# A change to a kernel

A Trainium2 kernel in raw Bass. Each change is traced through the code before it is run; then its result is given, and at the end why.

## The inputs

From the reference program:

~~~python
kernel_name = 'mk_seq_postln_d2_jaxref_r8_1966e7'
~~~

The reference program's inputs, by name, type and shape:

~~~text
L0_attn_x: float32 [16, 256, 128]
L0_attn_wq: float32 [128, 128]
L0_attn_wk: float32 [128, 128]
L0_attn_wv: float32 [128, 128]
L0_attn_wo: float32 [128, 128]
L0_ffn_Wfc_s: float32 [128, 512]
L0_ffn_bfc_s: float32 [512]
L0_ffn_Wproj_s: float32 [512, 128]
L0_ffn_bproj_s: float32 [128]
L0_ffn_Wr: float32 [128, 8]
L0_ffn_Wfc: float32 [8, 128, 512]
L0_ffn_bfc: float32 [8, 512]
L0_ffn_Wproj: float32 [8, 512, 128]
L0_ffn_bproj: float32 [8, 128]
L1_attn_Wq: float32 [128, 1024]
L1_attn_bq: float32 [1024]
L1_attn_Wk: float32 [128, 1024]
L1_attn_bk: float32 [1024]
L1_attn_Wv: float32 [128, 1024]
L1_attn_bv: float32 [1024]
L1_attn_Wo: float32 [1024, 128]
L1_attn_bo: float32 [128]
L1_ffn_ln_gamma: float32 [128]
L1_ffn_ln_beta: float32 [128]
L1_ffn_fc1_q: int32 [128, 512]
L1_ffn_fc1_scales: float32 [1, 512]
L1_ffn_fc1_bias: float32 [512]
L1_ffn_fc2_q: int32 [512, 128]
L1_ffn_fc2_scales: float32 [4, 128]
L1_ffn_fc2_bias: float32 [128]
~~~

## The kernel

This version passes the check below. Parts that the changes do not touch are left out, as marked.

~~~python
from contextlib import ExitStack
import numpy as np
import concourse.bass as bass
from concourse import mybir
F32 = mybir.dt.float32
BF16 = mybir.dt.bfloat16
F16 = mybir.dt.float16
U32 = mybir.dt.uint32
F32R = mybir.dt.float32r
I32 = mybir.dt.int32
ALU = mybir.AluOpType
ACT = mybir.ActivationFunctionType
AX = mybir.AxisListType
P = 128
D = 128
B, S = 16, 256
N = B * S
NT = N // P
TPB = S // P
H0, DK0 = 16, 8
NS = 3
SLOTS = 6
KST = SLOTS * DK0
ROW = H0 * S
VW = 32
NE, HID = 8, 512
EXP = NE + 1
HC = HID // P
# ... lines 29 to 34 left out
UNITS = 12
# ... lines 36 to 45 left out
PER = ROUTED // CHUNKS
ARENA2 = -(-(6 * NT * NE + 9 * NT + NT * NE // 2 + 2 * NE * (NT + 1) + 4 * NE + 2 * NT * NE + 4 * ROUTED
             + TCOLS * 7 + 2 * TCOLS + NE * NT) // 64) * 64
class Batch:
    def __init__(self, quad, rem, of=4, total=B):
        self.quad, self.rem, self.of, self.total = quad, rem, of, total
    def plus(self, k):
        r = self.rem + k
        return Batch(self.quad + r // self.of, r % self.of, self.of, self.total)
    def count(self, per, k=0):
        return self.quad * (self.of * per) + (self.rem * per + k)
    def fixed(self):
        return isinstance(self.quad, int)
    def index(self):
        return self.of * self.quad + self.rem if self.fixed() else None
    def valid(self):
        return not self.fixed() or 0 <= self.index() < self.total
def over_blocks(eng, step, tail=True):
    step(0)
    with eng.Fori(1, NBLK) as n:
        step(n)
    if tail:
        step(NBLK)
def has(n):
    return not isinstance(n, int) or 0 <= n < NBLK
def wait(eng, sem, value):
    if not isinstance(value, int) or value > 0:
        eng.wait_ge(sem, value)
def over_sequences(eng, first, step, end=B + 1):
    for b in range(first, 2):
        step(Batch(b // 4, b % 4))
    loops = (B - 4) // 4
    with eng.Fori(0, loops) as i:
        for r in range(4):
            step(Batch(i, 2 + r).plus(0))
# ... lines 81 to 86 stand in the diff
    loops = (B - AHEAD - 2) // 4
    with eng.Fori(0, loops) as i:
        for r in range(4):
            step(Batch(i, 2 + r).plus(0))
    for b in range(2 + 4 * loops, B):
        step(Batch(b // 4, b % 4))
# ... lines 93 to 98 stand in the diff
    loops = (NBLK - 4) // 2
    with eng.Fori(0, loops) as i:
        for k in range(2, 4):
            step(Batch(i, 0, 2, NBLK).plus(k))
    for n in range(2 + 2 * loops, NBLK + 1):
        step(block4(n))
def block4(n):
    return Batch(n // 2, n % 2, 2, NBLK)
def expert(k):
    return (k + 1) % EXP
def build(nc, t):
    ctx = ExitStack()
    with ctx:
        def sb(name, shape, dt=F32):
            return ctx.enter_context(nc.sbuf_tensor(name, shape, dt))
        def sem(name):
            return ctx.enter_context(nc.semaphore(name))
        bank = [ctx.enter_context(nc.psum_tensor(f"bank{i}", [P, 512], F32)) for i in range(8)]
        X = sb("X", [P, NT, D])
        XT = sb("XT", [P, N])
        b1 = sb("b1", [P, EXP, HC])
        def part(s):
            return parts[:, s:2 * NS - s:2 * NS - 1 - 2 * s, :]
        wqkvf = sb("wqkvf", [P, 3 * H1 * DH1])
        wq, wk, wv = (wqkvf[:, i * H1 * DH1:(i + 1) * H1 * DH1] for i in range(3))
        brow = wqkvf[:, 0:BIAS // 2].bitcast(BF16)
        wo = sb("wo", [P, 8, D])
        bq = sb("bq", [P, 8])
        bk = sb("bk", [P, 8])
        bv = sb("bv", [P, H1 * DH1])
        bo = sb("bo", [P, D])
        lead = sb("lead", [P, 6 * D + 2 * S])
        a0 = lead[:, 0:6 * D].rearrange("p (k d) -> p k d", d=D)
        rope = lead[:, 6 * D:].rearrange("p (k t) -> p k t", k=2)
        yg = lead[:, 0:4 * TPB * D].rearrange("p (r k d) -> p r k d", r=2, d=D)
# ... lines 134 to 153 left out
        def carve(arena):
            at = [0]
            def piece(words, dt=F32):
                at[0] += words
                ap = arena[:, at[0] - words:at[0]]
                return ap if dt is F32 else ap.bitcast(dt)
# ... lines 160 to 214 left out
        beat = sb("beat", [P, UNITS + 1])
        xn = sb("xn", [P, TBK, D])
        with ExitStack() as stage1:
# ... lines 218 to 220 left out
            ET = sb1("ET", [P, UNITS, 512])
            w1 = sb1("w1", [P, EXP, HID])
        with ExitStack() as stage2:
# ... lines 224 to 227 left out
            w1_coarse = sb2("w1_coarse", [P, EXP, HID], F32R)
            xsT = sb2("xsT", [P, 2, 2, P], F32R)
            spare = sb2("spare", [P, 8192 + UNITS * 512 - ARENA2 - 2 * BLK - EXP * HID - 4 * P])
            w1_fine = sb2("w1_fine", [P, EXP, HID], F32R)
            w2 = sb2("w2", [P, EXP, HC, D])
        w1p = (w1_coarse, w1_fine)
        arenaA3 = sb("arenaA3", [P, 8192])
        ET3 = sb("ET3", [P, UNITS, 512])
# ... lines 236 to 246 left out
        before = piece2(NE * (NT + 1)).rearrange("p (e n) -> p e n", e=NE)
        fill, tend, tbase, sbase = (piece2(NE) for _ in range(4))
        more = piece2(NE * NT).rearrange("p (e n) -> p e n", e=NE)
        place = piece2(NT * NE).rearrange("p (n e) -> p n e", e=NE)
        slotf = piece2(ROUTED)
        part_i = piece2(ROUTED, I32)
        tile_f, lane_f = piece2(ROUTED), piece2(ROUTED)
        past = piece2(TCOLS * 7).rearrange("p (t e) -> p t e", e=7)
        tabf = piece2(TCOLS)
        iota_t, iota_l = moec[:, 0:TCOLS], moec[:, TCOLS:TCOLS + P]
        full = moec[:, TCOLS + P:TCOLS + P + NT]
        ident = moec[:, TCOLS + P + NT:TCOLS + P + 2 * NT]
        keepm = moec[:, TCOLS + P + 2 * NT:]
        pieceH = carve(arenaB)
        hidS = pieceH(2 * HC * BLK).rearrange("p (r c t) -> p r c t", r=2, c=HC)
        hidt = pieceH(2 * HID).rearrange("p (r n) -> p r n", r=2)
        hidT = pieceH(2 * HID).rearrange("p (r n) -> p r n", r=2)
        pieceS = carve(spare)
        at_tile = pieceS(ROUTED * TCOLS // 2, F16).rearrange("p (k t) -> p k t", k=ROUTED)
        xs = pieceS(4 * D).rearrange("p (r d) -> p r d", r=4)
        ys = pieceS(3 * D).rearrange("p (r d) -> p r d", r=3)
        at_lane = arenaC[:, :].bitcast(F16).rearrange("p (k t) -> p k t", k=ROUTED)
        QK = arenaA3[:, :].rearrange("p (r k c t) -> p r k c t", r=2, k=2, c=8)
        stack = arenaA[:, :].bitcast(BF16).rearrange("p (r k h t) -> p r k h t", r=4, k=2, h=8)
        piece4 = carve(arenaA3)
        hT = piece4(2 * BLK).rearrange("p (r t) -> p r t", r=2)
        yT = piece4(2 * HC * BLK).rearrange("p (r c t) -> p r c t", r=2, c=HC)
        xn2 = piece4(BLK).rearrange("p (t d) -> p t d", d=D)
        base4 = piece4(2 * BLK).rearrange("p (r t d) -> p r t d", r=2, d=D)
        yo = piece4(BLK).rearrange("p (t d) -> p t d", d=D)
        half_bias = piece4(D)
        scr = nc.dram_tensor("scr", (2, 2 * NS, DK0, H0, S), BF16).ap()
        maxscr = nc.dram_tensor("maxscr", (2, NS, H0, S), BF16).ap()
        bscr = nc.dram_tensor("bscr", (NS, BIAS), BF16).ap()
        x1 = nc.dram_tensor("x1", (N, D), F32).ap()
        y1 = nc.dram_tensor("y1", (TILES * P, D), F32).ap()
        a0_in = sem("a0_in")
# ... lines 284 to 290 stand in the diff
        w4_in = sem("w4_in")
        consts = sem("consts")
        proj_done = sem("proj_done")
        vp_done = sem("vp_done")
        rope_read = sem("rope_read")
        rope_step = sem("rope_step")
        part1 = sem("part1")
        part_step = sem("part_step")
        scr_out = sem("scr_out")
        stack_in = [sem(f"stack_in{i}") for i in range(4)]
        max_out = sem("max_out")
        max_in = [sem(f"max_in{i}") for i in range(4)]
        v_copied = sem("v_copied")
        max_ready = sem("max_ready")
        max_taken = sem("max_taken")
        nm_step = sem("nm_step")
        nmt_ready = sem("nmt_ready")
        nmt_copied = sem("nmt_copied")
        sc_ready = sem("sc_ready")
        exp_done = sem("exp_done")
        sel_done = sem("sel_done")
        av_ready = sem("av_ready")
        rden_done = sem("rden_done")
        att_done = sem("att_done")
        av_copied = sem("av_copied")
        avT_ready = sem("avT_ready")
        attT_ready = sem("attT_ready")
        attT_copied = sem("attT_copied")
        wo_ready = sem("wo_ready")
        ln_step = sem("ln_step")
        rstd_step = sem("rstd_step")
        xn_done = sem("xn_done")
        xn_kept = sem("xn_kept")
        xT_ready = sem("xT_ready")
        xT_copied = sem("xT_copied")
# ... lines 326 to 401 left out
        def _(sp):
            def load_block(now):
                b = now.plus(AHEAD + 2)
                if now.fixed() and now.index() < 0:
                    wait(sp, vp_done, b.index() - 3)
                else:
                    sp.wait_ge(sc_ready, now.count(UNITS, UNITS))
# ... lines 409 to 411 left out
                src = t["xT"][:, at:at + S] if b.fixed() else t["xT"][:, bass.ds(at, S)]
                sp.dma_start(xb[:, b.rem, :], src).then_inc(xb_in[b.rem], 16)
            sp.dma_start(a0[:, :, :], t["a0"]).then_inc(a0_in, 16)
            load_block(Batch(-2, 2))
            sp.dma_start(rope[:, :, :], t["rope"]).then_inc(rope_in, 16)
            load_block(Batch(-2, 3))
            for dst, name in ((wr, "wr"), (rank, "rank")):
                sp.dma_start(dst[:, :], t[name]).then_inc(wr_in, 16)
            sp.dma_start(brem[:, 0, :], t["ball"]).then_inc(wr_in, 16)
            for dst, name in ((identb, "identb"), (maskb, "maskb"), (identf, "identf")):
                sp.dma_start(dst[:, :], t[name]).then_inc(w_in, 16)
            for lo in (0, 64):
                sp.dma_start(stack[lo + KST:lo + KST + NS, :, 1, :, :].rearrange("p r h t -> p r (h t)"),
                             t["ones"]).then_inc(w_in, 16)
            def step(b):
                nxt, n = b.plus(1), b.plus(AHEAD)
                if nxt.valid():
                    slot = nxt.rem % 2
                    sp.wait_ge(nmt_copied, nxt.count(1, 1))
                    sp.dma_start(maxscr[slot].rearrange("s h t -> (s h) t"),
                                 nmt[0:NS * H0, slot, :]).then_inc(max_out, 16)
                    sp.wait_ge(max_out, nxt.count(16, 16))
                    for q in range(2):
                        row = 64 * q + KST
                        sp.dma_start(stack[row:row + NS, nxt.rem, 0, :, :].rearrange("p (g h) t -> p g (h t)", g=2),
                                     maxscr[slot].rearrange("s (g q h) t -> q s g (h t)", g=2, q=2)[q]
                                     ).then_inc(max_in[nxt.rem], 16)
                if n.valid():
                    slot = n.rem % 2
                    sp.wait_ge(part_step, n.count(3, 3))
                    sp.dma_start(scr[slot].rearrange("i d h t -> (d h) i t"), parts[:, :, :]).then_inc(scr_out, 16)
                    load_block(b)
                    sp.wait_ge(scr_out, n.count(16, 16))
                    for q in range(2):
                        row = 64 * q
                        for m in (3, 2, 1):
                            src = bass.AP(scr.tensor, slot * 2 * NS * DK0 * ROW + q * ROW // 2,
                                          [[ROW, m * DK0], [(2 * NS - m) * DK0 * ROW, 2], [1, ROW // 2]])
# ... lines 450 to 457 stand in the diff
            sp.dma_start(wo[:, :, :], t["wo"].rearrange("(c p) n -> p c n", p=P)).then_inc(w3_in, 16)
            for dst, name in ((bv, "bv"), (bo, "bo"), (fb2, "fb2")):
                sp.dma_start(dst[:, :], t[name].partition_broadcast(P)).then_inc(w3_in, 16)
            sp.dma_start(sumb[:, :, :], t["sumb"]).then_inc(bias_in, 16)
            sp.dma_start(moec[:, :], t["moec"]).then_inc(bias_in, 16)
            sp.wait_ge(bpart_step, 5)
            sp.dma_start(bscr.rearrange("s (p n) -> p s n", p=P), bparts[:, :, :]).then_inc(bscr_out, 16)
            sp.wait_ge(bscr_out, 16)
            sp.dma_start(brow[0:NS, :], bscr).then_inc(brow_in, 16)
            sp.wait_ge(xn_kept, B)
            for q in range(4):
                at = q * (NT // 4)
                sp.dma_start(x1.rearrange("(n p) d -> p n d", p=P)[:, at:at + NT // 4, :],
                             X[:, at:at + NT // 4, :]).then_inc(x1_out[q], 16)
            sp.wait_ge(idx_ready, 1)
            sp.dma_start(fq[:, 0, :], t["fc1_q"]).then_inc(fq_in, 16)
            sp.dma_start(fq[:, 1, :].rearrange("p (c n) -> p c n", c=HC),
                         t["fc2_q"].rearrange("(c p) n -> p c n", p=P)).then_inc(fq_in, 16)
            sp.dma_start(fs[:, 0, :], t["fc1_scales"].partition_broadcast(P)).then_inc(fq_in, 16)
            sp.dma_start(fs[:, 1, :], t["fc2_scales"].partition_broadcast(P)).then_inc(fq_in, 16)
            for k in range(TILES):
                sp.wait_ge(y_done, k + 1)
                sp.dma_start(y1[k * P:(k + 1) * P, :], ys[:, k % 3, :]).then_inc(y_out[k % 3], 16)
            sp.wait_ge(t_down, TILES)
            for dst, name in ((wq, "wq"), (wk, "wk"), (wv, "wv")):
                sp.dma_start(dst, t[name]).then_inc(w3_in, 16)
            sp.dma_start(spread, t["spread"]).then_inc(spread_in, 16)
            def store(n):
                if has(n):
                    sp.wait_ge(xo_done, n + 1)
                    out = t["out"].rearrange("(n p) d -> p n d", p=P)
                    out = out[:, n * TBK:(n + 1) * TBK, :] if isinstance(n, int) else out[:, bass.ds(n * TBK, TBK), :]
                    sp.dma_start(out, xn[:, :, :]).then_inc(out_done, 16)
            over_blocks(sp, store)
            sp.wait_ge(out_done, NBLK * 16)
        @block.tensor
        def _(pe):
            def head_rows(h, rows):
                g, r = divmod(h, HG)
                lo = 64 * (g % 2)
                return slice(lo, lo + rows), (g // 2) * HG + r
            def project(b):
                x = xb[:, b.rem, :]
                if b.fixed():
                    wait(pe, v_copied, b.count(1, -1))
                    wait(pe, rope_read, b.count(2, 0))
                pe.wait_ge(xb_in[b.rem], b.quad * 16 + 16)
                wait(pe, nmt_copied, b.count(1, -2))
                nc.tensor.matmul(bank[6][:, 0:S], a0[:, 0, :], x, start=True, stop=True)
                nc.tensor.matmul(bank[6][:, S:2 * S], a0[:, 1, :], x, start=True, stop=True).then_inc(proj_done, 1)
                wait(pe, attT_copied, b.count(1, -5))
                nc.tensor.matmul(bank[7][:, 0:S], a0[:, 2, :], x, start=True, stop=True)
                nc.tensor.matmul(bank[7][:, S:2 * S], a0[:, 3, :], x, start=True, stop=True).then_inc(proj_done, 1)
            def project_values(b):
                x = xb[:, b.rem, :]
                pe.wait_ge(rope_read, b.plus(1).count(2, 1) if b.plus(1).valid() else 2 * B)
                if not b.plus(1).valid():
                    pe.wait_ge(nmt_copied, b.count(1, -1))
                for i in range(TPB):
                    last = nc.tensor.matmul(bank[6][:, i * D:(i + 1) * D], x[:, i * P:(i + 1) * P], a0[:, 4, :],
# ... lines 518 to 528 stand in the diff
                    heads = range(4 * g, 4 * g + 4) if u == 0 else range(4 * g + 2 * u - 2, 4 * g + 2 * u)
                    pair.append(heads)
                keys = P if u == 0 else S
                q0 = 0 if u == 0 else P
# ... lines 533 to 548 stand in the diff
                    g, u = paired(2 * p + side)
                    heads = range(4 * g, 4 * g + 4) if u == 2 else range(4 * g + 2 * u, 4 * g + 2 * u + 2)
                    pair.append(heads)
                k0 = P if u == 2 else 0
                n_q = S - k0
                for n in range(len(heads)):
                    for side in range(2):
                        rows, hp = head_rows(pair[side][n], KST + NS)
                        last = nc.tensor.matmul(bank[side][:, n * n_q:(n + 1) * n_q],
                                                stack[rows, b.rem, 1, hp, k0:k0 + P], stack[rows, b.rem, 0, hp, k0:S],
                                                start=(n == 0), stop=True, skip_group_check=True)
                        if n == len(heads) - 1:
                            last.then_inc(sc_ready, 1)
            def weigh_values(b, g):
                pe.wait_ge(sel_done, b.count(UNITS, 6 * (g // 2) + 5 + g % 2))
                if g == 0:
                    pe.wait_ge(v_copied, b.count(1, 1))
                if g % 2 == 0:
                    wait(pe, av_copied, b.count(2, g // 2 - 1))
                out = bank[4 + g // 2][:, (g % 2) * S:(g % 2 + 1) * S]
                v = V0[:, b.rem]
                for r in range(HG):
                    h = HG * g + r
                    q = slice(VW * r, VW * (r + 1))
                    nc.tensor.matmul(out[q, :], v[:, 0, h, :], ET[:, 3 * g + r // 2, (r % 2) * S:(r % 2 + 1) * S],
                                     start=(g % 2 == 0), stop=False, skip_group_check=True)
                for r in range(HG):
                    h = HG * g + r
                    q = slice(VW * r, VW * (r + 1))
                    last = nc.tensor.matmul(out[q, P:S], v[:, 1, h, :], ET[:, 3 * g + 2, r * P:(r + 1) * P],
                                            start=False, stop=True, skip_group_check=True)
                last.then_inc(av_ready, 1)
            def transpose_values(b, a):
                pe.wait_ge(av_copied, b.count(2, a + 1))
                if a == 0:
# ... lines 584 to 594 left out
            def transpose_max(b):
                pe.wait_ge(nm_step, b.count(4, 4))
                wait(pe, ln_step, b.count(5, -14))
                if b.fixed():
                    wait(pe, v_copied, min(b.index() + 2, B))
# ... lines 600 to 625 left out
            def route(first, end):
                if first == 0:
                    pe.wait_ge(wr_in, 48)
                    pe.wait_ge(max_taken, B * UNITS)
                pe.wait_ge(xT_copied, -(-end // TPB))
                for i in range(first, end):
# ... lines 632 to 634 left out
            def step(b):
                now, nxt, nxt2, prev, prev2 = b, b.plus(1), b.plus(2), b.plus(-1), b.plus(-2)
                values, n = b.plus(AHEAD - 1), b.plus(AHEAD)
                for p in range(UNITS // 2):
# ... lines 639 to 669 left out
                    if b.fixed() and b.index() == B - 1:
                        early = NT - 4 * TPB
                        route(early * p // 6, early * (p + 1) // 6)
# ... lines 673 to 686 left out
            pe.wait_ge(exp_done, B * UNITS)
# ... lines 688 to 701 left out
            def shared_down(n):
# ... lines 703 to 706 left out
                for i in range(TBK):
# ... lines 708 to 710 left out
                    for c in range(HC):
                        last = nc.tensor.matmul(out, hidS[:, n % 2, c, i * P:(i + 1) * P], w2[:, NE, c, :],
# ... lines 713 to 732 left out
            def expert_up(k):
# ... lines 734 to 737 left out
                nc.tensor.matmul(out, ones_b[:, :], brow[:, bass.ds(e * HID, HID)], start=True, stop=False)
                for n, (v, u) in enumerate(PRODUCTS):
                    last = nc.tensor.matmul(out, xsT[:, k % 2, u, :],
                                            w1p[v][:, bass.ds(e, 1), :].rearrange("p o n -> p (o n)"),
# ... lines 742 to 750 left out
            def expert_down(k):
# ... lines 752 to 755 left out
                nc.tensor.matmul(out, ones_b[:, :], brow[:, bass.ds(e * D + NE * HID, D)], start=True, stop=False,
                                 skip_group_check=True)
                for c in range(HC):
                    last = nc.tensor.matmul(out, hidT[:, k % 2, c * P:(c + 1) * P],
                                            w2[:, bass.ds(e, 1), c, :].rearrange("p o d -> p (o d)"),
# ... lines 761 to 772 left out
            pe.wait_ge(w1_fined, EXP)
# ... lines 774 to 786 left out
            def transpose_sum(b):
                pe.wait_ge(c_xn, b.count(1, 1))
                if not b.fixed() or b.index() >= 2:
# ... lines 790 to 794 left out
            def project3(b, j):
# ... lines 796 to 810 left out
                else:
                    if b.fixed() and b.index() == 0 and j == 8:
# ... lines 813 to 818 left out
            def scores3(b, i):
                half, _, u, pairs = unit3(2 * i)
                pe.wait_ge(relu_done, b.count(16, 2 * pairs[-1] + 2))
                wait(pe, s3_taken, b.count(UNITS, 2 * i))
# ... lines 823 to 831 left out
            def weigh3(b, g):
                pe.wait_ge(s3_taken, b.count(UNITS, 6 * (g // 2) + 6))
# ... lines 834 to 836 left out
                wait(pe, c_copied, min(b.index() + (3 if g >= 2 else 2), B) if b.fixed() else b.count(1, 3 if g >= 2 else 2))
# ... lines 838 to 854 left out
            def spread3(b, v):
# ... lines 856 to 859 left out
                for i in range(2):
                    for part in range(2):
                        last = nc.tensor.matmul(bank[6 + v % 2][:, i * S:(i + 1) * S],
                                                spread_r[:, 2 * v + i, :], recs[:, part, :],
                                                start=(part == 0), stop=(part == 1))
# ... lines 865 to 872 left out
            def cosformer(b, beside={}):
                nxt, prev = b.plus(1), b.plus(-1)
                for i in range(UNITS // 2):
# ... lines 876 to 934 left out
            pe.wait_ge(s3_taken, UNITS * B)
            pe.wait_ge(att3_done, HG * (B - 1))
            pe.wait_ge(deq_step, 4)
            cosformer(Batch(B // 4, 0), {3: lambda: transpose4(block4(0)), 5: lambda: up4(block4(0))})
            transpose4(block4(1))
            pe.wait_ge(num_copied, HG * B)
            over_pairs(pe, ffn)
        @block.vector
        def _(dve):
            nc.vector.memset(V0[:, :, :, :, DK0 + 1:VW], 0.0)
            nc.vector.memset(V0[:, :, :, :, DK0:DK0 + 1], 1.0)
            nc.vector.memset(nmp[:, :, :, :], 0.0)
            nc.vector.memset(ones3[:, :, :], 0.0).then_inc(ones_step, 1)
            dve.wait_ge(ones_step, 1)
            for g in range(HG):
                nc.vector.memset(ones3[:, g, g:g + 1], 1.0)
            nc.vector.memset(epsc[:, :], EPS)
            nc.vector.memset(mhalf[:, :], -0.5).then_inc(consts, 1)
            def pass_on():
                nc.vector.tensor_copy(beat[:, UNITS:UNITS + 1], mhalf[:, 0:1])
            def rotate(b):
                wait(dve, rope_step, b.count(1, 0))
                for k in range(2):
                    dve.wait_ge(proj_done, b.count(2, k + 1))
                    nc.vector.tensor_tensor(ropet[:, k], bank[6 + k][:, :].rearrange("p (a t) -> p a t", a=2),
                                            rope[:, :, :], op=ALU.mult).then_inc(rope_read, 1)
                dve.wait_ge(rope_read, b.count(2, 2))
                wait(dve, part_step, b.count(3, 0))
                nc.vector.tensor_tensor(qk[:, :, :], ropet[:, :, 0, :], ropet[:, :, 1, :], op=ALU.add).then_inc(rope_step, 1)
            def take_max(b, i):
                g, u = paired(i)
                dve.wait_ge(max_ready, b.count(UNITS, i + 1))
                if i == 0:
                    wait(dve, nm_step, b.count(4, 0))
                if u == 0:
# ... lines 970 to 976 stand in the diff
                wait(dve, nmt_ready, b.count(1, 0))
                nc.vector.tensor_copy(nmp[:, :, 0, :], nm[:, :, :]).then_inc(nm_step, 1)
                dve.wait_ge(nm_step, b.count(4, 1))
                nc.vector.tensor_tensor(nmr[:, :, :], nm[:, :, :], nmp[:, :, 0, :], op=ALU.subtract).then_inc(nm_step, 1)
                dve.wait_ge(nm_step, b.count(4, 2))
                nc.vector.tensor_copy(nmp[:, :, 1, :], nmr[:, :, :]).then_inc(nm_step, 1)
                dve.wait_ge(nm_step, b.count(4, 3))
                nc.vector.tensor_tensor(nmp[:, :, 2, :], nmr[:, :, :], nmp[:, :, 1, :], op=ALU.subtract).then_inc(nm_step, 1)
            def normalise(b, a):
                dve.wait_ge(avT_ready, b.count(2, a + 1))
                av = bank[7 - a][:, :].rearrange("p (n d) -> p n d", d=VW)
                nc.vector.reciprocal(rden[:, a], av[:, :, DK0:DK0 + 1]).then_inc(rden_done, 1)
                dve.wait_ge(rden_done, b.count(2, a + 1))
                if a == 0:
                    wait(dve, attT_ready, b.count(1, 0))
                half = att0[:, :, a * D // 2:(a + 1) * D // 2].rearrange("p t (h d) -> p t h d", d=DK0)
                nc.vector.tensor_tensor(half, av[:, :, 0:DK0].rearrange("p (t h) d -> p t h d", t=TPB),
# ... lines 994 to 1001 stand in the diff
                nc.vector.tensor_tensor(yres[:, 0:TPB, :], bank[6][:, 0:TPB * D].rearrange("p (t d) -> p t d", d=D),
                                        x, op=ALU.add).then_inc(ln_step, 1)
            def statistics(b):
                dve.wait_ge(ln_step, b.count(5, 1))
                for i in range(TPB):
                    nc.vector.bn_stats(bst[:, i, :], yres[:, i, :]).then_inc(ln_step, 1)
            def aggregate(b):
                dve.wait_ge(ln_step, b.count(5, 3))
                pass_on()
                for i in range(TPB):
                    nc.vector.bn_aggr(mv[:, i, :], bst[:, i, :]).then_inc(ln_step, 1)
            def apply_norm(b):
                dve.wait_ge(rstd_step, b.count(2, 2))
                wait(dve, xT_ready, b.count(1, 0))
                wait(dve, xn_kept, b.count(1, 0))
                for i in range(TPB):
                    last = nc.vector.tensor_scalar(xn[:, i, :], yres[:, i, :], mv[:, i, 0:1], rstd[:, i:i + 1],
                                                   ALU.subtract, ALU.mult)
                last.then_inc(xn_done, 1)
            def step(b):
                nxt2, prev, prev2, n = b.plus(2), b.plus(-1), b.plus(-2), b.plus(AHEAD)
                for p in range(UNITS // 2):
                    if nxt2.valid():
                        take_max(nxt2, 2 * p)
                        take_max(nxt2, 2 * p + 1)
                    if p == 1 and n.valid():
                        rotate(n)
                    if p == 2 and prev2.valid():
                        apply_norm(prev2)
                    if p in (3, 4) and prev.valid():
                        normalise(prev, p - 3)
                if nxt2.valid():
                    split_max(nxt2)
                if prev.valid():
                    residual(prev)
# ... lines 1037 to 1049 left out
            dve.wait_ge(sc_ready, UNITS * B)
            dve.wait_ge(max_ready, UNITS * B)
# ... lines 1052 to 1060 left out
            gated(nc.vector.tensor_reduce(gmax, logits, axis=AX.X, op=ALU.max))
            gated(nc.vector.tensor_tensor(probs, logits, every(gmax), op=ALU.subtract))
            dve.wait_ge(gate_exp, 1)
            gated(nc.vector.tensor_reduce(gsum, prb2, axis=AX.X, op=ALU.add))
            gated(nc.vector.reciprocal(grec, gsum))
            gated(nc.vector.tensor_tensor(probs, prb2, every(grec), op=ALU.mult))
            for p, top, wm, sel in ((probs, top1, wmax, sel1), (prb2, top2, wmax2, sel2)):
                gated(nc.vector.tensor_reduce(top, p, axis=AX.X, op=ALU.max))
                gated(nc.vector.tensor_tensor(ge, p, every(top), op=ALU.is_ge))
                gated(nc.vector.tensor_tensor(wt, ge, ranks, op=ALU.mult))
                gated(nc.vector.tensor_reduce(wm, wt, axis=AX.X, op=ALU.max))
                gated(nc.vector.tensor_tensor(sel, wt, every(wm), op=ALU.is_equal))
                if sel is sel1:
# ... lines 1074 to 1080 left out
            def shared_sum(n):
# ... lines 1082 to 1084 left out
                x = X[:, n * TBK:(n + 1) * TBK, :]
# ... lines 1086 to 1092 left out
            def give_slots():
# ... lines 1094 to 1104 left out
                slotted(nc.vector.tensor_reduce(fill, more, axis=AX.X, op=ALU.add))
# ... lines 1106 to 1110 left out
                for k, sel in enumerate((sel1, sel2)):
                    slotted(nc.vector.tensor_tensor(wt, place, sel, op=ALU.mult))
                    slotted(nc.vector.tensor_reduce(slotf[:, k * NT:(k + 1) * NT], wt, axis=AX.X, op=ALU.add))
# ... lines 1114 to 1118 left out
            def give_experts():
                slotted(nc.vector.tensor_tensor(past, iota_t.rearrange("p (t o) -> p t o", o=1).to_broadcast([P, TCOLS, 7]),
                                                tend[:, None, 0:7].to_broadcast([P, TCOLS, 7]), op=ALU.is_ge))
                slotted(nc.vector.tensor_reduce(tabf, past, axis=AX.X, op=ALU.add))
# ... lines 1123 to 1164 left out
            def add_experts(b):
                slot = b.rem % 2
                at = b.count(TPB)
                g = gsel[:, :, at:at + TPB] if b.fixed() else gsel[:, :, bass.ds(at, TPB)]
                wait(dve, c_step, b.count(9, 0))
                nc.vector.tensor_copy(gs[:, :, :], g).then_inc(c_step, 1)
                dve.wait_ge(yg_in[slot], (b.quad * 2 + b.rem // 2) * 64 + 64)
                dve.wait_ge(c_step, b.count(9, 1))
                for i in range(TPB):
                    x = X[:, at + i, :] if b.fixed() else X[:, bass.ds(at + i, 1), :].rearrange("p o d -> p (o d)")
# ... lines 1175 to 1206 left out
            def add_bias3(b, u):
                dve.wait_ge(p3_ready, b.count(UNITS, u + 9))
# ... lines 1209 to 1214 left out
            def weight3(b, j):
                dve.wait_ge(s3_ready, b.count(UNITS, j + 1))
# ... lines 1217 to 1247 left out
            def residual3(b):
                dve.wait_ge(o3_ready, b.count(1, 1))
                at = b.count(TPB)
                x = X[:, at:at + TPB, :] if b.fixed() else X[:, bass.ds(at, TPB), :]
# ... lines 1252 to 1264 left out
            def apply3(b):
                dve.wait_ge(rstd3_step, b.count(2, 2))
                at = b.count(TPB)
                for i in range(TPB):
                    x = X[:, at + i, :] if b.fixed() else X[:, bass.ds(at + i, 1), :].rearrange("p o d -> p (o d)")
# ... lines 1270 to 1272 left out
            def cosformer(b, beside={}):
                nxt, prev, prev2 = b.plus(1), b.plus(-1), b.plus(-2)
                for j in range(UNITS):
# ... lines 1276 to 1301 left out
            def tile4(n, i):
                at = n.count(TBK, i)
                return X[:, at, :] if n.fixed() else X[:, bass.ds(at, 1), :].rearrange("p o d -> p (o d)")
# ... lines 1305 to 1320 left out
                dve.wait_ge(down4_ready, n.count(1, 1))
                dve.wait_ge(base_step, n.count(2, 2))
                wait(dve, xo_done, n.count(1))
                nc.vector.scalar_tensor_tensor(yo[:, :, :], bank[4 + n.rem][:, :].rearrange("p (t d) -> p t d", d=D), 0.5,
                                               base4[:, n.rem], op0=ALU.mult, op1=ALU.add).then_inc(z_step, 1)
                dve.wait_ge(z_step, n.count(9, 10))
                for i in range(TBK):
                    nc.vector.bn_stats(bst[:, i, :], yo[:, i, :]).then_inc(z_step, 1)
                dve.wait_ge(z_step, n.count(9, 14))
                pass_on()
                for i in range(TBK):
                    nc.vector.bn_aggr(mv[:, i, :], bst[:, i, :]).then_inc(z_step, 1)
            def apply_last(n):
                dve.wait_ge(rstd4_step, n.count(2, 2))
                wait(dve, out_done, n.count(16))
                for i in range(TBK):
                    last = nc.vector.tensor_scalar(xn[:, i, :], yo[:, i, :], mv[:, i, 0:1], rstd[:, i:i + 1],
                                                   ALU.subtract, ALU.mult)
                last.then_inc(xo_done, 1)
            def ffn(n):
                nxt2, prev = n.plus(2), n.plus(-1)
                if nxt2.valid():
                    moments(nxt2)
                    apply_pre(nxt2)
                if prev.valid():
                    residual4(prev)
                    apply_last(prev)
            def prepare(n):
                moments(n)
                apply_pre(n)
            cosformer(Batch(B // 4, 0), {1: lambda: prepare(block4(0)), 5: lambda: prepare(block4(1))})
            ffn(block4(0))
            apply3(Batch(0, B - 1).plus(0))
            dve.wait_ge(xn3_done, B)
            nc.vector.tensor_copy(beat[:, UNITS:UNITS + 1], mhalf[:, 0:1]).then_inc(z_step, 9)
# ... lines 1356 to 1372 stand in the diff
                if u == 0:
                    wait(act, av_ready, b.count(4, g - 3))
                nc.scalar.activation(ET[:, 3 * g + u, :], bank[i % 2][:, :], ACT.Exp, scale=DK0 ** -0.5).then_inc(exp_done, 1)
            def copy_values(b):
                act.wait_ge(vp_done, b.count(1, 1))
                wait(act, av_ready, b.count(4, -12))
                nc.scalar.activation(V0[:, b.rem, :, :, 0:DK0],
                                     bank[6][:, 0:TPB * D].rearrange("p (t h d) -> p t h d", t=TPB, d=DK0),
                                     ACT.Copy).then_inc(v_copied, 1)
            def first_part(b):
                act.wait_ge(rope_step, b.count(1, 1))
                wait(act, scr_out, b.count(16, 0))
                nc.scalar.activation(part(0), qk[:, :, :], ACT.Copy).then_inc(part1, 1)
            def copy_av(b, a):
                act.wait_ge(av_ready, b.count(4, 2 * a + 2))
                wait(act, avT_ready, b.count(2, a - 1))
                nc.scalar.activation(av0[:, a], bank[4 + a][:, :], ACT.Copy).then_inc(av_copied, 1)
            def second_part(b):
                act.wait_ge(part_step, b.count(3, 1))
                nc.scalar.activation(part(1), rem1[:, :, :], ACT.Copy).then_inc(part_step, 1)
            def copy_att(b):
                act.wait_ge(attT_ready, b.count(1, 1))
                wait(act, wo_ready, b.count(1, 0))
                nc.scalar.activation(attT0[:, :], bank[7][:, 0:S], ACT.Copy).then_inc(attT_copied, 1)
            def copy_tokens(b):
                act.wait_ge(xT_ready, b.count(1, 1))
                at = b.count(S)
                x = XT[:, at:at + S] if b.fixed() else XT[:, bass.ds(at, S)]
                nc.scalar.activation(x, bank[7][:, 0:S], ACT.Copy).then_inc(xT_copied, 1)
            def copy_max(b):
                act.wait_ge(nmt_ready, b.count(1, 1))
                wait(act, max_out, b.count(16, -16))
                nc.scalar.activation(nmt[:, b.rem % 2, :], bank[6][:, 0:S // 2].bitcast(BF16), ACT.Copy).then_inc(nmt_copied, 1)
            def step(b):
                nxt, prev, prev2 = b.plus(1), b.plus(-1), b.plus(-2)
                values, n = b.plus(AHEAD - 1), b.plus(AHEAD)
                for i in range(UNITS):
# ... lines 1410 to 1430 left out
            def coarse(experts):
                for k in experts:
                    nc.scalar.activation(w1_coarse[:, k, :], w1[:, k, :], ACT.Copy).then_inc(w1_split, 1)
# ... lines 1434 to 1436 left out
            act.wait_ge(max_ready, UNITS * B)
            act.wait_ge(w1_in, (1 + 2 * EXP) * 16)
# ... lines 1439 to 1444 left out
            for n in range(NBLK):
                for c in range(HC):
# ... lines 1447 to 1449 left out
                    nc.scalar.activation(hidS[:, n % 2, c, :], bank[c][:, :], ACT.Gelu_apprx_tanh,
                                         bias=b1[:, 0, c:c + 1]).then_inc(sgelu_done, 1)
# ... lines 1452 to 1465 left out
            def copy_sum(b):
                act.wait_ge(c_xT, b.count(1, 1))
                at = b.count(S)
                x = XT[:, at:at + S] if b.fixed() else XT[:, bass.ds(at, S)]
                nc.scalar.activation(x, bank[4][:, 0:S], ACT.Copy).then_inc(c_copied, 1)
            def cosformer(b, beside={}):
# ... lines 1472 to 1476 left out
                for j in range(UNITS):
                    if j in beside:
                        beside[j]()
                    if j < 8 and nxt.valid():
                        act.wait_ge(p3_ready, nxt.count(UNITS, j + 1))
                        if j == 0:
                            wait(act, s3_ready, nxt.count(UNITS, -UNITS))
# ... lines 1484 to 1514 left out
            act.wait_ge(s3_ready, UNITS * B)
# ... lines 1516 to 1519 left out
        def _(pool):
            zero = pool.to_reg(0.0)
            def remainder(b):
                pool.wait_ge(part1, b.count(1, 1))
                nc.gpsimd.tensor_tensor(rem1[:, :, :], qk[:, :, :], part(0), op=ALU.subtract).then_inc(part_step, 1)
            def third_part(b):
                pool.wait_ge(part_step, b.count(3, 2))
                nc.gpsimd.tensor_tensor(part(2), rem1[:, :, :], part(1), op=ALU.subtract).then_inc(part_step, 1)
            def select(b, i):
                g, u = paired(i)
                pool.wait_ge(exp_done, b.count(UNITS, i + 1))
# ... lines 1531 to 1542 left out
            def keep(b):
                pool.wait_ge(xn_done, b.count(1, 1))
                at = b.count(TPB)
                x = X[:, at:at + TPB, :] if b.fixed() else X[:, bass.ds(at, TPB), :]
# ... lines 1547 to 1557 left out
            def step(b):
                prev2, n = b.plus(-2), b.plus(AHEAD)
                if b.fixed() and b.index() == B - 5:
                    split_bias()
                for i in range(UNITS):
# ... lines 1563 to 1582 left out
            def fine(experts):
                for k in experts:
                    pool.wait_ge(w1_split, 1 if k == NE else k + 2)
                    nc.gpsimd.tensor_tensor(w1_fine[:, k, :], w1[:, k, :], w1_coarse[:, k, :].bitcast(F32),
# ... lines 1587 to 1589 left out
            pool.wait_ge(sc_ready, UNITS * B)
            pool.wait_ge(max_ready, UNITS * B)
# ... lines 1592 to 1613 left out
            for k in range(TILES):
                wait(pool, t_xtr, k - 3)
                nc.gpsimd.indirect_dma_start(xs[:, k % 4, :], None, x1[:, :],
                                             bass.IndirectOffsetOnAxis(ap=idx[:, k:k + 1], axis=0)
# ... lines 1618 to 1627 left out
            def fetch_experts(b):
                slot = b.rem % 2
                at = b.count(TPB)
                mine = slotu[:, :, at:at + TPB] if b.fixed() else slotu[:, :, bass.ds(at, TPB)]
                wait(pool, c_step, b.count(9, -12) if not b.fixed() or b.index() >= 2 else 0)
# ... lines 1633 to 1635 left out
                for k in range(2):
                    for i in range(TPB):
                        nc.gpsimd.indirect_dma_start(yg[:, slot, k * TPB + i, :], None, y1[:, :],
                                                     bass.IndirectOffsetOnAxis(ap=idxs[:, slot, k, i:i + 1], axis=0)
# ... lines 1640 to 1645 left out
            def keep_sum(b):
                pool.wait_ge(c_xn, b.count(1, 1))
                at = b.count(TPB)
                x = X[:, at:at + TPB, :] if b.fixed() else X[:, bass.ds(at, TPB), :]
                nc.gpsimd.tensor_copy(x, xn[:, 0:TPB, :]).then_inc(c_kept, 1)
            def cosformer(b):
                nxt2, prev = b.plus(2), b.plus(-1)
                if nxt2.valid():
                    fetch_experts(nxt2)
                    finish_sum(nxt2)
                    wait(pool, p3_ready, nxt2.count(UNITS, -UNITS))
# ... lines 1657 to 1659 left out
                    x = XT[:, at:at + S] if nxt2.fixed() else XT[:, bass.ds(at, S)]
# ... lines 1661 to 1671 left out
            pool.wait_ge(s3_ready, UNITS * B)
            nc.gpsimd.tensor_tensor(half_bias[:, :], fb2[:, :], mhalf[:, 0:1].to_broadcast([P, D]), op=ALU.mult).then_inc(bias_step, 1)
            def twice(n):
                at = n.count(TBK)
                x = X[:, at:at + TBK, :] if n.fixed() else X[:, bass.ds(at, TBK), :]
# ... lines 1677 to 1681 left out
            def ffn(n):
# ... lines 1683 to 1685 left out
                if n.valid():
                    if n.fixed() and n.index() == 0:
# ... lines 1688 to 1707 left out
    at = np.arange(P)
# ... lines 1709 to 1724 left out
def layout(i):
# ... lines 1726 to 1730 left out
    b1 = np.concatenate([i["L0_ffn_bfc_s"][None], i["L0_ffn_bfc"]]).reshape(EXP, HC, P).transpose(2, 0, 1)
    ball = np.concatenate([i["L0_ffn_bfc"].reshape(-1), i["L0_ffn_bproj"].reshape(-1), i["L0_ffn_bproj_s"]])
    return {
        "x": x, "xT": x.T, "a0": np.stack([w.T for w in a0], 1),
        "wr": i["L0_ffn_Wr"], "w1s": i["L0_ffn_Wfc_s"], "w1": i["L0_ffn_Wfc"], "w2s": i["L0_ffn_Wproj_s"],
        "w2": i["L0_ffn_Wproj"], "b1": b1, "ball": ball.reshape(P, BCOL),
# ... lines 1737 to 1755 left out
~~~

## The check

Each version is built for the chip and then run in the instruction-level simulator with its race detector on. The run must end, and the outputs must be finite and agree with the reference within bounds. A version can fail by a data race, a semaphore race, a deadlock, NaN or inf, wrong values, a read of memory that it has not written, or a refusal by the build. The simulator fills memory that was never written with NaN and refuses most reads of bytes that still belong to an earlier tile. The race detector takes semaphore waits and drains, with what follows from them, as order. Queue order serves between TensorE's matmuls and transposes, except in the row-tile case below; on another engine it does not order a compute instruction's write after an earlier compute instruction's read, whatever the distance. It also counts as data races, when nothing orders them, two engines on one PSUM bank and 32-partition quadrant, reads included; two matmuls from different row tiles of one tiling mode into one bank and quadrant; and two Pool instructions in which different Q7 cores both read or both write the same 16 partitions, the cores being counted from each operand's start partition. A wait on an engine's compute instruction covers its earlier compute instructions. Most reads of SBUF or PSUM bytes last written under another tensor's name are refused, padding included.

## Change 1, to the kernel above

~~~diff
--- before.py
+++ after.py
@@ -81,6 +81,7 @@
     for b in range(2 + 4 * loops, end):
         step(Batch(b // 4, b % 4))
 AHEAD = 4
+LATER = {0: 8, 10: 4, 11: 5, 12: 6, 13: 7}
 def over_heads(eng, step):
     for b in range(-AHEAD, 2):
         step(Batch(b // 4, b % 4))
@@ -93,6 +94,10 @@
 def paired(i):
     p, side = divmod(i, 2)
     return 2 * (p // 3) + side, p % 3
+def early(b):
+    return b.fixed() and b.index() < 2
+def max_bank(b, p):
+    return 0 if early(b) and p % 2 == 1 else 2
 def over_pairs(eng, step):
     for n in range(1, 2):
         step(block4(n))
@@ -284,7 +289,7 @@
         rope_in = sem("rope_in")
         w_in = sem("w_in")
         wr_in = sem("wr_in")
-        x_in = sem("x_in")
+        x_in = [sem(f"x_in{i}") for i in range(4)]
         xb_in = [sem(f"xb_in{i}") for i in range(4)]
         w1_in = sem("w1_in")
         w3_in = sem("w3_in")
@@ -450,8 +455,6 @@
                             sp.dma_start(stack[row:row + m * DK0, n.rem, :, :, :].rearrange("p k h t -> p k (h t)"),
                                          src).then_inc(stack_in[n.rem], 16)
                             row += m * DK0
-                if b.fixed() and b.index() == -2:
-                    sp.dma_start(X[:, :, :], t["x"].rearrange("(n p) d -> p n d", p=P)).then_inc(x_in, 16)
             over_heads(sp, step)
             for dst, name in ((bq, "bq"), (bk, "bk"), (dtab, "dtab"), (fb1, "fb1"), (gam, "gam"), (bet, "bet")):
                 sp.dma_start(dst[:, :], t[name]).then_inc(w3_in, 16)
@@ -518,11 +521,12 @@
                                             start=True, stop=True)
                 last.then_inc(vp_done, 1)
             def max_pair(b, p):
+                first = max_bank(b, p)
                 if b.fixed() and b.index() == 0 and p == 0:
                     pe.wait_ge(w_in, 80)
                 if p == 0:
                     pe.wait_ge(stack_in[b.rem], (b.quad + 1) * 96)
-                wait(pe, max_taken, b.count(UNITS, 2 * p))
+                wait(pe, max_taken, b.count(UNITS, 2 * p - (2 if early(b) else 0)))
                 pair = []
                 for side in range(2):
                     g, u = paired(2 * p + side)
@@ -533,16 +537,18 @@
                 for n in range(len(heads)):
                     for side in range(2):
                         rows, hp = head_rows(pair[side][n], KST)
-                        nc.tensor.matmul(bank[2 + side][:, n * keys:(n + 1) * keys],
+                        nc.tensor.matmul(bank[first + side][:, n * keys:(n + 1) * keys],
                                          stack[rows, b.rem, 0, hp, q0:q0 + P], stack[rows, b.rem, 1, hp, 0:keys],
                                          start=(n == 0), stop=False, skip_group_check=True)
                 for side in range(2):
-                    diag = bank[2 + side][:, :].rearrange("p (h k) -> p h k", k=keys)[:, :, keys - P:keys]
+                    diag = bank[first + side][:, :].rearrange("p (h k) -> p h k", k=keys)[:, :, keys - P:keys]
                     nc.tensor.matmul(diag, identb[:, :], maskb[:, None, :].to_broadcast([P, len(heads), P]),
                                      start=False, stop=True, skip_group_check=True).then_inc(max_ready, 1)
             def score_pair(b, p):
                 if p == 0:
                     pe.wait_ge(max_in[b.rem], (b.quad + 1) * 32)
+                    if b.fixed() and b.index() == 0:
+                        pe.wait_ge(max_taken, 2 * UNITS)
                 wait(pe, exp_done, b.count(UNITS, 2 * p))
                 pair = []
                 for side in range(2):
@@ -970,7 +976,7 @@
                     out, keys = nm[:, 0, 4 * g:4 * g + 4], P
                 else:
                     out, keys = nm[:, 1, 4 * g + 2 * u - 2:4 * g + 2 * u], S
-                nc.vector.tensor_reduce(out, bank[2 + i % 2][:, :].rearrange("p (h k) -> p h k", k=keys),
+                nc.vector.tensor_reduce(out, bank[max_bank(b, i // 2) + i % 2][:, :].rearrange("p (h k) -> p h k", k=keys),
                                         axis=AX.X, op=ALU.max, negate=True).then_inc(max_taken, 1)
             def split_max(b):
                 dve.wait_ge(max_taken, b.count(UNITS, UNITS))
@@ -994,8 +1000,7 @@
                                         rden[:, a].rearrange("p (t h) d -> p t h d", t=TPB)
                                         .to_broadcast([P, TPB, H0 // 2, DK0]), op=ALU.mult).then_inc(att_done, 1)
             def residual(b):
-                if b.fixed() and b.index() == 0:
-                    dve.wait_ge(x_in, 16)
+                dve.wait_ge(x_in[b.rem], b.quad * 16 + 16)
                 dve.wait_ge(wo_ready, b.count(1, 1))
                 at = b.count(TPB)
                 x = X[:, at:at + TPB, :] if b.fixed() else X[:, bass.ds(at, TPB), :]
@@ -1356,17 +1361,35 @@
             over_pairs(dve, ffn)
         @block.scalar
         def _(act):
+            def load_rows(b):
+                at = b.count(TPB)
+                src = t["x"].rearrange("(n p) d -> p n d", p=P)
+                if b.fixed():
+                    act.dma_start(X[:, at:at + TPB, :], src[:, at:at + TPB, :]).then_inc(x_in[b.rem], 16)
+                else:
+                    act.dma_start(X[:, bass.ds(at, TPB), :], src[:, bass.ds(at, TPB), :]).then_inc(x_in[b.rem], 16)
+            def load_expert(e):
+                if isinstance(e, int):
+                    n = expert(e) - 1
+                    first, second = (t["w1s"], t["w2s"]) if n < 0 else (t["w1"][n], t["w2"][n])
+                    act.dma_start(w1[:, e, :], first).then_inc(w1_in, 16)
+                    act.dma_start(w2[:, e], second.rearrange("(c p) n -> p c n", p=P)).then_inc(w1_in, 16)
+                else:
+                    act.dma_start(w1[:, bass.ds(e, 1), :], t["w1"].rearrange("e p n -> p e n")[:, bass.ds(e, 1), :]
+                                  ).then_inc(w1_in, 16)
+                    act.dma_start(w2[:, bass.ds(e, 1)].rearrange("p o c n -> p (o c) n"),
+                                  t["w2"].rearrange("e (c p) n -> p e c n", p=P)[:, bass.ds(e, 1)]
+                                  .rearrange("p o c n -> p (o c) n")).then_inc(w1_in, 16)
             def load_later(b):
-                part = {-1: 0, 0: 1, 1: 2, 14: 3, 15: 4}.get(b.index() if b.fixed() else None)
-                if part is None:
-                    return
-                if part == 0:
-                    act.dma_start(b1[:, :, :], t["b1"]).then_inc(w1_in, 16)
-                for e in range(2 * part, min(2 * part + 2, EXP)):
-                    n = expert(e) - 1
-                    act.dma_start(w1[:, e, :], t["w1s"] if n < 0 else t["w1"][n]).then_inc(w1_in, 16)
-                    act.dma_start(w2[:, e], (t["w2s"] if n < 0 else t["w2"][n])
-                                  .rearrange("(c p) n -> p c n", p=P)).then_inc(w1_in, 16)
+                if b.fixed():
+                    if b.index() == -1:
+                        act.dma_start(b1[:, :, :], t["b1"]).then_inc(w1_in, 16)
+                    if b.index() in LATER:
+                        load_expert(LATER[b.index()])
+                elif b.rem % 2 == 0:
+                    load_expert(b.quad * 2 + (b.rem // 2 - 1) % 2)
+                if b.valid():
+                    load_rows(b)
             def exponentials(b, i):
                 g, u = paired(i)
                 act.wait_ge(sc_ready, b.count(UNITS, i + 1))
~~~

### Trace

1. The hunks, in order.
- `LATER = {0: 8, 10: 4, 11: 5, 12: 6, 13: 7}` is added.
- `early` and `max_bank` are added: odd pairs of batches 0 and 1 put their maxima in banks 0 and 1 instead of 2 and 3.
- `x_in` becomes four semaphores.
- The SP load of all of `X` at b = -2 is removed.
- `max_pair` writes `bank[first + side]` and waits two units less when early.
- `score_pair` for batch 0 waits `max_taken` >= 24.
- `take_max` reads `bank[max_bank(...) + i % 2]`.
- `residual` waits `x_in[b.rem]` for every batch.
- The Activation queue gains `load_rows` (X, `x_in`) and `load_expert` (w1, w2, `w1_in`), and `load_later` is rewritten.

2. Early maxima. For b=0:
- p=0 uses banks 2/3 and needs no wait.
- p=1 uses 0/1, and its wait value is 2-2=0.
- p=2 uses 2/3 and waits for 2, which is p=0 taken.
- p=3 uses 0/1 and waits for 4, which is p=1 taken.

For b=1:
- p=0 waits for 10. Units 8 and 9 of batch 0 (p=4) were the last in banks 2/3, and 10 covers them.
- p=1 waits for 12. Batch 0's p=5 was the last in 0/1, and 12 covers it.

For b=2, p=0 waits for the full 24. The reuse distance is right.

3. Does `take_max` read the same bank? For i=2, `max_bank(b, 1)` is 0 plus 0, and for i=3 it is 0 plus 1. PE wrote `bank[first + side]` with the same p, and `max_ready` >= i+1 orders the read. The two sides agree.

4. Can scores on banks 0/1 overlap the early maxima? Batch 0's `score_pair` waits `max_taken` >= 2*UNITS = 24, which is every unit of batches 0 and 1. Could that hang? DVE takes maxima of `nxt2` in step b, so batches 0 and 1 are taken in steps -2 and -1. The SP step ships batch nxt's maxima, so batch 0's scores belong to step 0. The PE step's call lines are left out; the SP and DVE steps show this order. All 24 are produced before it, so there is no cycle. Batch 2 keeps banks 2/3.

5. `x_in`. `load_rows(b)` runs for valid b, and the call line of `load_later` is left out. The old keys -1, 0, 1, 14, 15 and the new keys 10 to 13 fit the plain b of `over_heads`. Batch 0 gives `x_in[0]` 16, and `residual(0)` waits for 16. Batch 4 is quad 1, rem 0 and waits for 32; batch 15 is quad 3, rem 3 and waits for 64. Could batch 4's increments meet batch 0's wait? `residual(0)` is in DVE step 1, and batch 4's rows go out three steps later. By then the Activation queue has passed waits that depend on later DVE work such as `nmt_ready` chains. Rows are batch-private: `at` = 8 for batch 4, i.e. tiles 8 and 9. `keep` writes them only after `xn_done`, which follows `residual`. No clash shows.

6. Which experts are loaded, by hand? `over_heads` runs fixed b = -4..1, then loops = (16-4-2)//4 = 2 trips with `Batch(i, 2 + r).plus(0)`, then fixed 10..15. `plus(0)` normalises, so r=2 gives quad i+1, rem 0.
- b=-1: b1. b=0: expert slot 8.
- i=0, r=0: quad 0, rem 2. `b.quad * 2 + (b.rem // 2 - 1) % 2` = 0 + (0 % 2) = 0.
- i=0, r=2: quad 1, rem 0. (0 - 1) % 2 is 1 in Python, so e = 2+1 = 3.
- i=1, r=0: quad 1, rem 2. e = 2+0 = 2.
- i=1, r=2: quad 2, rem 0. e = 4+1 = 5.
- b=10: 4; b=11: 5; b=12: 6; b=13: 7.

Slots written: 8, 0, 3, 2, 5, 4, 5, 6, 7. Slot 1 is never loaded and slot 5 is loaded twice.

7. Does the call argument rescue this? With `nxt` the looped indices would be 3..10, giving slots 3, 2, 5, 4 and still no slot 1. No printed reading covers 0..3.

8. Does the count notice? b1 is 1 DMA and nine loads are 18, total 19; `act.wait_ge(w1_in, (1 + 2 * EXP) * 16)` is 19*16. The wait passes, so there is no hang. The addresses stay in range, with a highest dynamic e of 5 against 8 experts.

9. The double load. At b=8 the Activation queue issues DMAs into `w1[:, 5]` and `w2[:, 5]`; at b=11 it issues two more into the same bytes. Is anything between them a wait for the first? The first DMAs' own completion signal is `w1_in`, and its printed wait is the 19*16 one after the heads loop. The Trainium skill's page "DMA: Bandwidth & Descriptors" says two DMAs on one queue are not ordered, and only the completion semaphore orders them. Values would be identical (`t["w1"][5]` both times, since `expert(5) - 1` = 5), but they are still two writes to the same bytes: a write-write data race if nothing orders them.

10. The missing slot. After the wait, `coarse` copies `w1[:, k, :]` for its experts, and `expert_up` and `expert_down` use slot 1 by register index. The bytes of `w1[:, 1]` and `w2[:, 1]` have no writer in the printed code. This would be a read of never-written memory, or NaN in the experts' outputs, but only after the heads loop.

11. Operand legality of the dynamic loads. The partition is dim 0 on the SBUF side, the last dim is contiguous, dtypes match, and Activation is an HWDGE issuer. A merged `(o c)` with o = 1 is plain.

12. Ranking. The bank change closes through the 24-unit wait and the `x_in` split through its own counts. The expert index is wrong on every schedule. Its first consequence is the second load of slot 5 at b=11, which no printed wait on `w1_in` orders after the one at b=8, so a data race is the forecast. The unwritten slot 1 is met later, in `coarse`, and is the alternative if the detector takes DMAs of one queue as ordered.

Verdict before the run: it fails with a data race (chance of passing: 3 in 100).

### Result

The version read memory that it had not written, or went out of bounds.

~~~text
RuntimeError: Attempt to read data for sbuf tensor w1 (id: 62) accessed memory that's uninitialized
~~~

## Trying a fix

Steps 6 and 10 found it: the message's w1 read is `coarse` reaching slot 1, which `(b.rem // 2 - 1) % 2` never selects. The looped batches 2, 4, 6, 8 must select 0, 1, 2, 3; removing the modulo does that and ends the double load of slot 5.

~~~diff
--- before.py
+++ after.py
@@ -1388,5 +1388,5 @@
                         load_expert(LATER[b.index()])
                 elif b.rem % 2 == 0:
-                    load_expert(b.quad * 2 + (b.rem // 2 - 1) % 2)
+                    load_expert(b.quad * 2 + (b.rem // 2 - 1))
                 if b.valid():
                     load_rows(b)
~~~

The looped slots become 0+0, 2-1, 2+0 and 4-1, that is 0, 1, 2, 3. With 8 and 4 to 7 every slot is written once, in both w1 and w2, and the count stays 19*16. The dynamic offset stays in range. The remaining risk is a fault in the row loads or early banks that the unwritten slot hid; the trace closed both by counts, partly through left-out lines. Chance of passing: 88 in 100.

The patched version passed the check.

The pass confirms the slot arithmetic: each of the nine slots is now loaded once, which cures the fault, though the patched version was not run on a chip. No order is added and nothing is given up. "the message's w1 read is `coarse` reaching slot 1" rests on the code, since the message gives neither instruction nor slot. The bank and `x_in` hunks were not run alone.

## Why change 1 failed

The deciding rule comes from the check: bytes must be written before they are read. A completion count alone does not ensure it, because it counts DMAs and not the slots they fill. Before the change, `range(2 * part, min(2 * part + 2, EXP))` over parts 0 to 4 named each slot once.

By the code, a chip would be harmed too. Nothing loads slot 1 of `w1` or `w2`, so that expert would compute with whatever those bytes held (not run).

The trace in hindsight. Steps 6 and 10 found the fault. The error is the ranking in steps 9 and 12, "so a data race is the forecast".

It was then assumed, without support, that the checker would report this pair before anything else. The run named the unwritten read instead. Both loads of slot 5 had been issued by then, and no race between them was reported.

The printed facts favoured the other outcome. The missing slot fails on every schedule. Step 12 itself called the wrong index certain, yet put first the consequence that depends on whether the detector takes DMAs of one queue as ordered.

The patched version has no double load, since slot 5 is then written only at b = 11. The counts in steps 2, 6 and 8 hold on recount.

To carry over. When unrolled loads become a loop with a computed slot, list every slot written over all trips and the fixed part, because a completion count can be exact with one slot doubled and another missing. The missing slot is certain on any schedule; put a race between two writes ahead of it only where no chain of waits orders them.
